# A change to a kernel

A Trainium2 kernel in raw Bass. Each change is traced through the code before it is run; then its result is given, and at the end why.

## The inputs

From the reference program:

~~~python
kernel_name = 'mk_hybrid_d1_jaxref_r8_64bb93'
~~~

The reference program's inputs, by name, type and shape:

~~~text
L0_attn_a_x: float32 [8, 512, 128]
L0_attn_a_Wq: float32 [128, 128]
L0_attn_a_Wk: float32 [128, 128]
L0_attn_a_Wv: float32 [128, 128]
L0_attn_a_Wb: float32 [16, 128]
L0_attn_a_Wo: float32 [128, 128]
L0_attn_a_conv_q: float32 [128, 4]
L0_attn_a_conv_k: float32 [128, 4]
L0_attn_a_conv_v: float32 [128, 4]
L0_attn_a_o_norm_w: float32 [8]
L0_attn_b_Wq: float32 [128, 128]
L0_attn_b_Wk: float32 [128, 128]
L0_attn_b_Wv: float32 [128, 128]
L0_attn_b_Wo: float32 [128, 128]
L0_attn_b_bo: float32 [128]
L0_ffn_Wg: float32 [128, 8]
L0_ffn_W1: float32 [8, 128, 256]
L0_ffn_W2: float32 [8, 256, 128]
~~~

## The kernel

This version passes the check below. Parts that the changes do not touch are left out, as marked.

~~~python
from contextlib import ExitStack
import concourse.bass as bass
from concourse import mybir
F32 = mybir.dt.float32
F32R = mybir.dt.float32r
ALU = mybir.AluOpType
ACT = mybir.ActivationFunctionType
AX_X = mybir.AxisListType.X
B, L, D = 8, 512, 128
H, HD = 16, 8
KC = 4
E, FF = 8, 256
EV = E // 2
CH = 64
NCH = L // CH
NT = B * CH
J = NT // 128
BS = 4
NB = CH // BS
O_GROUPS = ((0, 6), (6, 12), (12, NB))
PAIRS = BS * (BS - 1) // 2
FC = FF // 128
HV = HD + 1
# ... lines 24 to 26 left out
def due(count):
    return not isinstance(count, int) or count > 0
def held(eng, count):
    return count if isinstance(count, int) else eng.snap(eng.to_reg(count))
def bc(ap, axis, n):
    ap = ap.unsqueeze(axis)
    shape = list(ap.shape)
    shape[axis] = n
    return ap.to_broadcast(shape)
def build(nc, d, out):
    with ExitStack() as ctx:
        def sb(name, shape, dtype=F32):
            return ctx.enter_context(nc.sbuf_tensor(name, shape, dtype))
        def sem(name):
            return ctx.enter_context(nc.semaphore(name))
# ... lines 42 to 48 stand in the diff
        wtap_h = sb("wtap_h", [128, 3 * KC + 1, D], F32R)
        wtap_l = sb("wtap_l", [128, 3 * KC + 1, D], F32R)
# ... lines 51 to 60 left out
        w2 = sb("w2", [128, E, FC, D])
# ... lines 62 to 83 left out
        pin = sb("pin", [128, 2, HD, CH])
# ... lines 85 to 87 left out
        wv = sb("wv", [128, 2 * HD, CH])
# ... lines 89 to 92 left out
        prod = prod_mem[:].rearrange("p (n m e j) -> p n m e j", n=NB, m=HD, e=HV)
# ... lines 94 to 96 left out
        hist = hist_mem[:].rearrange("p (n m d s) -> p n m d s", n=NB + 1, m=HD, d=HD)
# ... lines 98 to 113 left out
        xf = sb("xf", [128, J, D])
        xfT = sb("xfT", [128, NT])
# ... lines 116 to 123 stand in the diff
        pick = sb("pick", [128, J, E])
        psum = sb("psum", [128, J])
        rsum = sb("rsum", [128, J])
        gate = sb("gate", [128, J, E])
        gate_now = sb("gate_now", [128, J, E])
# ... lines 129 to 150 left out
        lin_at = [slice(oq_size + NT * k, oq_size + NT * (k + 1)) for k in range(3)]
        lin = oq_mem[:, lin_at[0]].rearrange("p (j d) -> p j d", j=J)
        linT = oq_mem[:, lin_at[1]]
# ... lines 154 to 161 stand in the diff
        s_beta = nc.dram_tensor("s_beta", [NCH, B, H, CH], F32, kind="Internal").ap()
        s_o = nc.dram_tensor("s_o", [B, H, HD, CH], F32, kind="Internal").ap()
# ... lines 164 to 175 left out
        beta_ready, silu_ready = sem("beta_ready"), sem("silu_ready")
        squared, norms, norm_max = sem("squared"), sem("norms"), sem("norm_max")
# ... lines 178 to 184 stand in the diff
        o_squared, o_norms, o_log = sem("o_squared"), sem("o_norms"), sem("o_log")
        o_rnorm, on_ready, o_projected = sem("o_rnorm"), sem("on_ready"), sem("o_projected")
# ... lines 187 to 190 left out
        routed, route, lsub_ready = sem("routed"), sem("route"), sem("lsub_ready")
        pexp_ready, gate_ready, gate_taken = sem("pexp_ready"), sem("gate_ready"), sem("gate_taken")
        z_ready, hid_ready, y_part = sem("z_ready"), sem("hid_ready"), sem("y_part")
        even_scaled, odd_scaled = sem("even_scaled"), sem("odd_scaled")
        added, odd_added = sem("added"), sem("odd_added")
# ... lines 196 to 204 left out
        x3_ready = sem("x3_ready")
        psum_inv = sem("psum_inv")
# ... lines 207 to 223 stand in the diff
        @block.sync
        def _(sp):
            def load_x(c):
                taken = held(sp, J * c)
                sp.wait_ge(go, 1)
                if due(taken):
                    sp.wait_ge(xn_ready, taken)
                sp.dma_start(x_in[:].rearrange("p j d -> p (j d)"), d["x"][c]).then_inc(x_loaded, 16)
            def pairs_out(c):
# ... lines 233 to 238 left out
                    sp.dma_start(s_qkv[c, z].rearrange("b p t -> p b t"),
                                 qkv[:, z, :].rearrange("p (b t) -> p b t", b=B)).then_inc(qkv_stored, 16)
# ... lines 241 to 251 stand in the diff
                                 s_qkv[c, z + 1].rearrange("b (h d) t -> (b h) (d t)", h=H)).then_inc(kv_loaded, 16)
                sp.dma_start(beta_p[:], s_beta[c].rearrange("b h t -> (b h) t")).then_inc(kv_loaded, 16)
            def q_in(c):
                last, matched, stored = held(sp, c), held(sp, 3 * c), held(sp, 16 * 4 * (c + 1))
                sp.wait_ge(go, 1)
                sp.wait_ge(qkv_stored, stored)
                if due(last):
                    sp.wait_ge(q_turned, last)
                    sp.wait_ge(qk_products, matched)
                sp.dma_start(q_p[:].rearrange("p d t -> p (d t)"),
                             s_qkv[c, 0].rearrange("b (h d) t -> (b h) (d t)", h=H)).then_inc(q_loaded, 16)
            def heads_out(c):
                last, this, stored = held(sp, c), held(sp, NG * (c + 1)), held(sp, 16 * (c + 1))
# ... lines 265 to 270 left out
                sp.wait_ge(o_stored, stored)
# ... lines 272 to 284 left out
            def load_mid(c):
                last, stored = held(sp, c), held(sp, 16 * (c + 1))
# ... lines 287 to 349 left out
        def _(pool):
# ... lines 351 to 362 left out
            tt = nc.gpsimd.tensor_tensor
            keys, values = wv[:, 0:HD], wv[:, HD:2 * HD]
            by_step = wv[:].rearrange("p f (n j) -> p f j n", j=BS)
            k_step = pin[:, 0].rearrange("p d (n j) -> p d j n", j=BS)
            q_step = q_p[:].rearrange("p d (n j) -> p d j n", j=BS)
            turned = q_t[:].rearrange("p (n j) d -> p n j d", j=BS)
            def delta_keys(c):
# ... lines 370 to 376 stand in the diff
                    last = tt(kk[:, :, FIRST[i]:FIRST[i + 1]], by_step[:, 0:HD, i + 1:], bc(k_step[:, :, i], 2, BS - 1 - i),
                              ALU.mult)
                    last.then_inc(pre, 1)
                tt(values, pin[:, 1], bc(beta_p[:], 1, HD), ALU.mult).then_inc(pre, 1)
            def delta_solve(c):
                base = PRE_OPS * c + 2 + BS - 1
                pool.wait_ge(kdot_ready, c + 1)
                for i in range(BS - 1):
                    part = wv_part[:, :, 0:BS - 1 - i]
                    pool.wait_ge(pre, base + 2 * i)
                    tt(part, bc(by_step[:, :, i], 2, BS - 1 - i), bc(kdot[:, FIRST[i]:FIRST[i + 1]], 1, 2 * HD), ALU.mult
                       ).then_inc(pre, 1)
                    pool.wait_ge(pre, base + 2 * i + 1)
                    tt(by_step[:, :, i + 1:], by_step[:, :, i + 1:], part, ALU.subtract).then_inc(pre, 1)
            def delta_queries(c):
# ... lines 392 to 395 left out
                tt(qk[:, :, 0], q_step[:, :, 0], k_step[:, :, 0], ALU.mult).then_inc(qk_products, 1)
                tt(qk[:, :, 1:3], bc(q_step[:, :, 1], 2, 2), k_step[:, :, 2:4], ALU.mult).then_inc(qk_products, 1)
                tt(qk[:, :, 3], q_step[:, :, 2], k_step[:, :, 3], ALU.mult).then_inc(qk_products, 1)
            def delta_outputs(c, g):
                first, end = O_GROUPS[g]
                n, at = slice(first, end), GROUP_OPS * (NG * c + g)
# ... lines 402 to 432 left out
            def step1(i, ahead=True, moe=True):
                if ahead:
                    delta_keys(i + 1)
                if not moe:
                    delta_outputs(i, 0)
                if ahead:
                    delta_solve(i + 1)
                if moe:
                    delta_outputs(i, 0)
                    moe_add(i - 2, 3)
                if ahead:
                    delta_queries(i + 1)
                delta_outputs(i, 1)
                if moe:
                    moe_add(i - 2, 5)
                    moe_finish(i - 2)
                delta_outputs(i, 2)
# ... lines 450 to 466 left out
        def _(act):
            def norm_rows(src, dst, neg_mean, square_sum, rstd, c, mean_ready, centred, squared, log, ready, done):
# ... lines 469 to 479 left out
                nc.scalar.activation(rstd[:], square_sum[:], ACT.Ln, bias=eps_ln[:], scale=1.0 / D).then_inc(log, 1)
                act.wait_ge(log, c + 1)
                nc.scalar.activation(rstd[:], rstd[:], ACT.Exp, scale=-0.5).then_inc(ready, 1)
                act.wait_ge(ready, c + 1)
                for j in range(J):
                    nc.scalar.activation(dst[:, j], dst[:, j], ACT.Copy, scale=rstd[:, j:j + 1]).then_inc(done, 1)
# ... lines 486 to 493 left out
            def lin_rstd(c):
# ... lines 495 to 497 left out
                nc.scalar.activation(rstd[:], rstd[:], ACT.Exp, scale=-0.5).then_inc(rstd_ready, 1)
            def delta_turn(c):
                act.wait_ge(q_loaded, 16 * (c + 1))
# ... lines 501 to 506 stand in the diff
                    act.wait_ge(projected, 4 * c)
                if not first:
                    for x in (xnT_h, xnT_l):
                        nc.scalar.copy(x[:, :, 0:KC - 1], x[:, :, CH:CH + KC - 1]).then_inc(halo_kept, 1)
                    act.wait_ge(halo_kept, 2 * c)
                nc.scalar.copy(xnT_h[:, :, KC - 1:], bank[:, tb, :].rearrange("p (b t) -> p b t", b=B)
                               ).then_inc(xnT_ready, 1)
            def prep_sigmoid(c, z):
                src = bank[:, (QB, KB, QB)[z], :]
                act.wait_ge(projected, 4 * c + z + 1)
                nc.scalar.activation(sig[:, z], src, ACT.Exp, scale=-1.0).then_inc(sig_exp, 1)
                act.wait_ge(sig_exp, 3 * c + z + 1)
                nc.scalar.activation(sig[:, z], sig[:, z], ACT.Ln, bias=one_col[:]).then_inc(sig_log, 1)
                act.wait_ge(sig_log, 3 * c + z + 1)
                nc.scalar.activation(sig[:, z], sig[:, z], ACT.Exp, scale=-1.0).then_inc(sig_ready, 1)
            def prep_beta(c):
# ... lines 523 to 525 left out
                nc.scalar.activation(beta_T[:], bank[0:H, KB, :], ACT.Exp, scale=-1.0).then_inc(beta_exp, 1)
# ... lines 527 to 529 left out
                nc.scalar.activation(beta_T[:], beta_T[:], ACT.Exp, scale=-1.0).then_inc(beta_ready, 1)
# ... lines 531 to 558 left out
            def moe_exp(n):
                act.wait_ge(lsub_ready, n + 1)
                nc.scalar.activation(pexp[:].rearrange("p j e -> p (j e)"), lsub[:].rearrange("p j e -> p (j e)"),
                                     ACT.Exp).then_inc(pexp_ready, 1)
            def moe_split(n):
                act.wait_ge(xfT_ready, n + 1)
                if due(FC * E * n):
                    act.wait_ge(z_ready, FC * E * n)
                nc.scalar.copy(xT_h[:], xfT[:]).then_inc(xT_ready, 1)
            def moe_expert(n, e):
                if due(E * n + e - 1):
                    act.wait_ge(y_part, E * n + e - 1)
                for f in range(FC):
                    act.wait_ge(z_ready, FC * (E * n + e) + f + 1)
                    nc.scalar.activation(hid[:, e % 2, f], bank[:, ZB + f, :], ACT.Relu).then_inc(hid_ready, 1)
# ... lines 574 to 579 left out
            def moe_scale(n, e, wide=True):
                act.wait_ge(y_part, E * n + e + 1)
                if e < 2:
                    act.wait_ge(gate_taken, n + 1)
                if e % 2 == 0:
                    if due(EV * n + e // 2):
                        act.wait_ge(added, EV * n + e // 2)
# ... lines 587 to 589 left out
                elif e > 3:
                    act.wait_ge(odd_added, EV * n + e // 2 - 1)
                for j in range(J):
                    last = nc.scalar.activation((x_odd if e == 1 else y_odd if e % 2 else y_even)[:, j],
# ... lines 594 to 615 stand in the diff
                if moe:
                    moe_expert(n, 3)
# ... lines 618 to 644 stand in the diff
                    prep_norm(c)
            def lin_xT(c):
# ... lines 647 to 649 left out
                nc.scalar.copy(linT, bank[:, TB, :]).then_inc(xnT_ready, 1)
# ... lines 651 to 669 left out
            def lin_outT(c):
                act.wait_ge(lin_transposed, c + 1)
                nc.scalar.copy(linT, bank[:, MB, :]).then_inc(linT_ready, 1)
# ... lines 673 to 677 left out
            nc.scalar.copy(wtap_h[:], wtap).then_inc(taps_split, 1)
# ... lines 679 to 685 left out
            prep_xnT(1, tb=TB)
            prep_norm(0)
            for z in range(3):
                prep_sigmoid(1, z)
            prep_beta(1)
            prep_square(1)
# ... lines 692 to 704 stand in the diff
                moe_scale(n - 1, 7)
                if lin:
                    lin_v(i)
                moe_expert(n, 1)
# ... lines 709 to 734 left out
                if pre:
                    lin_exp(i + 1)
                if lin:
                    moe_exp(n + 1)
                else:
                    moe_scale(n, 7)
# ... lines 741 to 747 stand in the diff
            moe_scale(n, 0)
            moe_scale(n, 1)
            moe_expert(n, 3)
            lin_xT(0)
            moe_scale(n, 2)
            moe_expert(n, 4)
# ... lines 754 to 773 left out
        def _(pe):
# ... lines 775 to 789 left out
            def prep_project(c, z):
                if z == 0:
                    pe.wait_ge(xnT_ready, c + 1)
                    pe.wait_ge(xnT_rest, c + 1)
                if z < 2:
                    if due(c):
                        pe.wait_ge(qk_ready, 2 * c)
                else:
                    pe.wait_ge(silu_ready, 3 * c + 1)
                split_matmul(bank[:, (QB, KB, QB)[z], :],
                             [(KC * z + k, slice(k, k + CH)) for k in range(KC)]).then_inc(projected, 1)
            def prep_beta(c):
                pe.wait_ge(silu_ready, 3 * c + 2)
                split_matmul(bank[:, KB, :], [(3 * KC, slice(KC - 1, KC - 1 + CH))]).then_inc(projected, 1)
# ... lines 804 to 810 left out
            def out_norms(c):
                pe.wait_ge(o_squared, c + 1)
                if due(c):
                    pe.wait_ge(routed, c)
                if due(c):
                    pe.wait_ge(lsub_ready, c)
                nc.tensor.matmul(bank[:, MB, :], ones_block[:], osq[:], start=True, stop=True).then_inc(o_norms, 1)
            def out_project(c):
                pe.wait_ge(on_ready, c + 1)
                for j in range(J):
                    last = nc.tensor.matmul(bank[:, MB, 128 * j:128 * j + 128], on[:, 128 * j:128 * j + 128], wo_n[:],
# ... lines 822 to 834 left out
            def moe_up(n, e):
                if e == 0:
                    pe.wait_ge(xT_ready, n + 1)
                    pe.wait_ge(xT_rest, n + 1)
                for f in range(FC):
                    if due(FC * (E * n + e - 1) + f + 1):
                        pe.wait_ge(hid_ready, FC * (E * n + e - 1) + f + 1)
                    part = slice(128 * f, 128 * f + 128)
                    nc.tensor.matmul(bank[:, ZB + f, :], w1_h[:, e, part], xT_h[:], start=True, stop=False)
                    nc.tensor.matmul(bank[:, ZB + f, :], w1_h[:, e, part], xT_l[:], start=False, stop=False)
                    nc.tensor.matmul(bank[:, ZB + f, :], w1_l[:, e, part], xT_h[:], start=False, stop=True
                                     ).then_inc(z_ready, 1)
            def moe_down(n, e, wide=True, first=False):
                pe.wait_ge(hid_ready, FC * (E * n + e + 1))
                if e % 2 == 0 and wide and not first:
                    pe.wait_ge(even_scaled, scaled_even(n) + e // 2)
                elif e % 2 == 0:
                    if due(EV * n + e // 2):
                        pe.wait_ge(odd_scaled, EV * n + e // 2)
                elif not wide:
                    pe.wait_ge(added, EV * n + e // 2 + 1)
                elif first:
                    pe.wait_ge(step, 4 * NB * NCH)
                elif due(EV * n + e // 2):
                    pe.wait_ge(odd_scaled, EV * n + e // 2)
                for j in range(J):
                    tokens = slice(128 * j, 128 * j + 128)
                    for f in range(FC):
                        last = nc.tensor.matmul(bank[:, y_bank(e, wide), tokens], hid[:, e % 2, f, tokens], w2[:, e, f],
                                                start=(f == 0), stop=(f == FC - 1))
                last.then_inc(y_part, 1)
            def moe_expert(n, e, wide=True, first=False):
                moe_up(n, e)
                if e >= 1:
# ... lines 869 to 896 stand in the diff
                if moe:
# ... lines 898 to 907 stand in the diff
                    moe_down(n, E - 1, wide=False)
# ... lines 909 to 911 left out
            prep_transpose(0, tb=TB)
# ... lines 913 to 931 left out
            def lin_project(c):
# ... lines 933 to 938 left out
                for b in range(B):
                    for par in range(2):
                        last = nc.tensor.matmul(bank[64 * par:64 * par + 64, TB, 64 * b:64 * b + 64],
                                                linT[:, CH * b:CH * b + CH], wv_b[:, par], start=True, stop=True)
                last.then_inc(v_projected, 1)
            def lin_ktok(c):
                pe.wait_ge(phi_ready, 3 * c + 2)
                pe.wait_ge(lsub_ready, NCH + c)
                for half in range(2):
                    if half == 1:
                        pe.wait_ge(v_ready, 2 * (c + 1))
                    for q in range(4):
                        b = 4 * half + q
                        last = nc.tensor.transpose(bank[:, (MB, TB)[half], 128 * q:128 * q + 128],
                                                   phi_k[:, b].rearrange("p r t -> p (r t)"), ident[:])
                    last.then_inc(k_transposed, 1)
            def lin_scores(c, j):
                if j == 0:
                    taken = held(pe, c + 1)
                    pe.wait_ge(go, 1)
                    pe.wait_ge(qbd_ready, taken)
# ... lines 960 to 1079 left out
        def _(dve):
            tt, ts, stt, red = (nc.vector.tensor_tensor, nc.vector.tensor_scalar, nc.vector.scalar_tensor_tensor,
# ... lines 1082 to 1090 left out
            def normed(dst, src, mvt, r, j, done):
                ts(dst[:, j], src[:, j], mvt[:, j, 0:1], r[:, j:j + 1], ALU.subtract, ALU.mult).then_inc(done, 1)
# ... lines 1093 to 1096 left out
            def prep_silu(c, z):
                dve.wait_ge(sig_ready, 3 * c + z + 1)
                if z == 0:
                    if due(16 * 4 * c):
                        dve.wait_ge(qkv_stored, 16 * 4 * c)
                tt(qkv[:, z], bank[:, (QB, KB, QB)[z], :], sig[:, z], ALU.mult).then_inc(silu_ready, 1)
            def prep_qk(c):
                dve.wait_ge(norm_ready, c + 1)
# ... lines 1105 to 1138 stand in the diff
            def delta_kdot(c):
                dve.wait_ge(pre, PRE_OPS * c + BS)
                red(kdot[:], kk[:].rearrange("p d k n -> p k n d"), AX_X, ALU.add).then_inc(kdot_ready, 1)
            def delta_qdot(c):
                dve.wait_ge(qk_products, 3 * (c + 1))
                red(qdot[:, 0], qk[:, :, 0].rearrange("p d n -> p n d"), AX_X, ALU.add).then_inc(qdot_ready, 1)
                red(qdot[:, 1:], qk[:, :, 1:].rearrange("p d k n -> p k n d"), AX_X, ALU.add).then_inc(qdot_plain, 1)
            def delta_qdot_sign(c):
                dve.wait_ge(qdot_plain, c + 1)
                ts(qdot[:, 1:], qdot[:, 1:], -1.0, None, ALU.mult).then_inc(qdot_ready, 1)
            def delta_sum(c, g):
                first, end = O_GROUPS[g]
                dve.wait_ge(o_part, GROUP_OPS * (NG * c + g + 1))
# ... lines 1152 to 1155 left out
                red(o_p[:, :, BS * first:BS * end].rearrange("p m t -> p t m"),
                    oq_mem[:, oq_size * (g % 2):oq_size * (g % 2) + (end - first) * BS * HD * (HD + 1)].rearrange(
                        "p (t m d) -> p t m d", m=HD, d=HD + 1), AX_X, ALU.add).then_inc(o_summed, 1)
            def out_on(c):
                dve.wait_ge(o_rnorm, c + 1)
                tt(on[:], o_T[:], bank[:, MB, :], ALU.mult).then_inc(on_ready, 1)
            def out_residual(c):
                dve.wait_ge(o_projected, c + 1)
                dve.wait_ge(xr_loaded, 16 * (c + 1))
                tt(x_r[:], x_r[:], bank[:, MB, :].rearrange("p (j d) -> p j d", j=J), ALU.add).then_inc(xr_ready, 1)
# ... lines 1166 to 1171 left out
            def moe_logits(n):
                dve.wait_ge(routed, n + 1)
                lp = bank[:, MB, 0:J * E].rearrange("p (j e) -> p j e", j=J)
                nc.vector.tensor_copy(logit[:], lp).then_inc(route, 1)
                red(lmax[:], lp, AX_X, ALU.max).then_inc(route, 1)
# ... lines 1177 to 1207 stand in the diff
                moe_ties(n)
                moe_ranks(n)
            def moe_gate(n):
                moe_pick(n)
                moe_pick_sum(n)
                moe_pick_inverse(n)
                moe_weights(n)
# ... lines 1215 to 1234 stand in the diff
                last.then_inc(added, 1)
            def moe_add(n, e, src=x2):
                dve.wait_ge(even_scaled, scaled_even(n) + e // 2 + 1)
                if e:
                    dve.wait_ge(added, EV * n + e // 2)
                elif due(EV * n):
                    dve.wait_ge(odd_added, EV * n)
                tt(x2[:], y_even[:], src if src is x3 else src[:], ALU.add).then_inc(added, 1)
            dve.wait_ge(prep_loaded, 16 * PREP_W)
            tt(wtap[:, 0:3 * KC].rearrange("p (z k) f -> p z k f", k=KC), bc(wqkv[:], 2, KC),
               wtap[:, 0:3 * KC].rearrange("p (z k) f -> p z k f", k=KC), ALU.mult).then_inc(taps_scaled, 1)
            dve.wait_ge(pool_ready, POOL_ALL)
            dve.wait_ge(taps_split, 1)
            tt(wtap_l[:], wtap, wtap_h[:].bitcast(F32), ALU.subtract).then_inc(taps_split, 1)
            def between(i, blk, gap, prep, out, moe, ahead):
# ... lines 1250 to 1303 stand in the diff
                    delta_products(i, blk, first)
                    between(i, blk, 0, prep, out, moe, ahead)
                    delta_u(i, blk)
                    between(i, blk, 1, prep, out, moe, ahead)
                    delta_outer(i, blk)
                    between(i, blk, 2, prep, out, moe, ahead)
                    delta_state(i, blk)
                    between(i, blk, 3, prep, out, moe, ahead)
# ... lines 1312 to 1321 left out
            tt(w1_l[:], w1, w1_h[:].bitcast(F32), ALU.subtract).then_inc(w1_split, 1)
            ts(wo_n[:], wo_a[:], onorm[:], None, ALU.mult).then_inc(taps_ready, 1)
# ... lines 1324 to 1354 left out
            def lin_att(c, j):
# ... lines 1356 to 1358 left out
                tt(att[:, j % 2].rearrange("p r b i t -> p (r b i) t"),
                   bank[:, QB:QB + 2, :].rearrange("p r (n t) -> p (r n) t", t=CH),
                   bc(causal[:], 1, 16), ALU.mult).then_inc(att_ready, 1)
            def lin_out(c, j):
                dve.wait_ge(numer, J * c + j + 1)
                src = bank[:, (TB, MB)[j % 2], 0:H * HV].rearrange("p (h e) -> p h e", h=H)
                ts(den[:, j], src[:, :, HD], LIN_EPS, None, ALU.add).then_inc(den_ready, 1)
# ... lines 1366 to 1370 left out
            def lin_state(c):
                dve.wait_ge(state_parts, c + 1)
                for k in range(3):
                    nb = min(3, B - 3 * k)
                    tt(dstate[:, 3 * k:3 * k + nb].rearrange("p b h e -> p b (h e)"),
                       bank[:, k, 0:nb * H * HV].rearrange("p (b f) -> p b f", b=nb),
                       bc(state_mask[:].rearrange("p h e -> p (h e)"), 1, nb), ALU.mult).then_inc(state_masked, 1)
                dve.wait_ge(state_masked, 3 * (c + 1))
                tt(state[:], state[:], dstate, ALU.add).then_inc(state_ready, 1)
            def lin_residual(c):
                dve.wait_ge(lin_projected, c + 1)
                dve.wait_ge(kept, c + 1)
                if due(c):
                    dve.wait_ge(added, EV * (NCH + c - 1) + 1)
                tt(x3, x_keep[:], bank[:, MB, :].rearrange("p (j d) -> p j d", j=J), ALU.add).then_inc(x3_ready, 1)
                dve.wait_ge(x3_ready, c + 1)
                stats(x3, bn6f, mvf, bnf_done, mvf_ready, c)
            def lin_keep(c):
                if due(c):
                    dve.wait_ge(x3_ready, c)
# ... lines 1391 to 1397 stand in the diff
                if lin:
# ... lines 1399 to 1429 left out
                if pre:
                    lin_phi(i + 1)
# ... lines 1432 to 1440 stand in the diff
            lin_keep(0)
# ... lines 1442 to 1458 left out
def kernel(**inputs):
# ... lines 1460 to 1470 left out
    arrays = {
# ... lines 1472 to 1476 left out
        "onorm": np.tile(a("attn_a_o_norm_w"), H)[:, None],
# ... lines 1478 to 1480 left out
        "bo_rows": np.broadcast_to(a("attn_b_bo")[None], (128, D)),
        "wg": a("ffn_Wg"),
        "w1": a("ffn_W1").transpose(1, 0, 2),
        "w2": a("ffn_W2").reshape(E, FC, 128, D).transpose(2, 0, 1, 3),
# ... lines 1485 to 1491 stand in the diff
    arrays = {k: np.ascontiguousarray(v) for k, v in arrays.items()}
# ... lines 1493 to 1500 left out
~~~

## The check

Each version is built for the chip and then run in the instruction-level simulator with its race detector on. The run must end, and the outputs must be finite and agree with the reference within bounds. A version can fail by a data race, a semaphore race, a deadlock, NaN or inf, wrong values, a read of memory that it has not written, or a refusal by the build. The simulator fills memory that was never written with NaN and refuses most reads of bytes that still belong to an earlier tile.

## Change 1, to the kernel above

~~~diff
--- before.py
+++ after.py
@@ -42,7 +42,6 @@
         ident = sb("ident", [128, 128])
         ones_block = sb("ones_block", [128, 128])
         causal = sb("causal", [128, CH])
-        lower = sb("lower", [128, E, E])
         state_mask = sb("state_mask", [128, H, HV])
         head_mask = sb("head_mask", [128, HD])
         wqkv = sb("wqkv", [128, 3, D])
@@ -116,8 +115,9 @@
         logit = sb("logit", [128, J, E])
         lmax = sb("lmax", [128, J])
         lsub = sb("lsub", [128, J, E])
-        beaten = sb("beaten", [128, J, E, 2, E])
-        above, same = beaten[:, :, :, 0], beaten[:, :, :, 1]
+        beaten = sb("beaten", [128, J, E * E + E])
+        above = beaten[:, :, 0:E * E].rearrange("p j (e f) -> p j e f", e=E)
+        beside = beaten[:].rearrange("p j (b k) -> p j b k", b=EV)[:, :, :, E]
         rank = sb("rank", [128, J, E])
         chosen = sb("chosen", [128, J, E])
         pexp = sb("pexp", [128, J, E])
@@ -154,8 +154,8 @@
         x3 = oq_mem[:, lin_at[2]].rearrange("p (j d) -> p j d", j=J)
         bank = ctx.enter_context(nc.psum_tensor("bank", [128, 8, 512], F32))
         TB, QB, KB, MB, XB, ZB, YB = 0, 1, 2, 3, 4, 5, 7
-        k_now = bank[:, TB, :].rearrange("p (d t) -> p d t", d=HD)
-        nw = bank[:, YB, :].rearrange("p (d t) -> p d t", d=HD)
+        nw, k_now = [[bank[:, at, HD * CH // 2 * part:HD * CH // 2 * (part + 1)].rearrange("p (d t) -> p d t", d=HD)
+                      for at in (TB, YB)] for part in range(2)]
         def y_bank(e, wide):
             return YB if wide and e % 2 else XB
         s_qkv = nc.dram_tensor("s_qkv", [NCH, 3, B, D, CH], F32, kind="Internal").ap()
@@ -178,7 +178,7 @@
         norm_log, norm_ready, qk_ready = sem("norm_log"), sem("norm_ready"), sem("qk_ready")
         qkv_stored, kv_loaded, q_loaded = sem("qkv_stored"), sem("kv_loaded"), sem("q_loaded")
         pre, kdot_ready, q_turned = sem("pre"), sem("kdot_ready"), sem("q_turned")
-        taken, step, o_part = sem("taken"), sem("step"), sem("o_part")
+        taken, staged, step, o_part = sem("taken"), sem("staged"), sem("step"), sem("o_part")
         qk_products, qdot_plain, qdot_ready = sem("qk_products"), sem("qdot_plain"), sem("qdot_ready")
         oq_cleared, o_summed = sem("oq_cleared"), sem("o_summed")
         o_stored, o_loaded = sem("o_stored"), sem("o_loaded")
@@ -207,17 +207,17 @@
         WEIGHTS = [(ident[:], d["ident"]), (wqkv[:], d["wqkv"]), (wtap[:, 0:3 * KC], d["conv"]), (wtap[:, 3 * KC], d["wbeta"]),
                    (ones_block[:], d["ones_block"]),
                    (w1, d["w1"]), (wo_a[:], d["wo_a"]), (onorm[:], d["onorm"]), (wg[:], d["wg"]),
-                   (lower[:], d["lower"]), (w2[:], d["w2"]), (causal[:], d["causal"]),
+                   (w2[:], d["w2"]), (causal[:], d["causal"]),
                    (state_mask[:], d["state_mask"]), (head_mask[:], d["head_mask"]), (wqk_b[:], d["wqk_b"]),
                    (wv_b[:], d["wv_b"]), (wo_b[:], d["wo_b"]), (bo_rows[:], d["bo_rows"])]
         PREP_W = 5
         POOL_ALL = 10
-        TAKES = 4
+        HALF = CH // 2
         FIRST = [i * (BS - 1) - i * (i - 1) // 2 for i in range(BS)]
         PRE_OPS = 2 + (BS - 1) + 2 * (BS - 1)
         GROUP_OPS = BS + 5
         NG = len(O_GROUPS)
-        ROUTE_OPS = 8
+        ROUTE_OPS = 10
         def scaled_even(n):
             return EV * (n - NCH + 2)
         block = ctx.enter_context(nc.Block())
@@ -241,11 +241,11 @@
                 sp.dma_start(s_beta[c].rearrange("b h t -> h b t"),
                              beta_T[:].rearrange("h (b t) -> h b t", b=B)).then_inc(qkv_stored, 16)
             def pairs_in(c):
-                stored, last, matched = held(sp, 16 * 4 * (c + 1)), held(sp, TAKES * c), held(sp, 3 * c)
+                stored, last, matched = held(sp, 16 * 4 * (c + 1)), held(sp, 6 * c), held(sp, 3 * c)
                 sp.wait_ge(go, 1)
                 sp.wait_ge(qkv_stored, stored)
                 if due(last):
-                    sp.wait_ge(taken, last)
+                    sp.wait_ge(staged, last)
                     sp.wait_ge(qk_products, matched)
                 for z in range(2):
                     sp.dma_start(pin[:, z].rearrange("p d t -> p (d t)"),
@@ -370,7 +370,7 @@
                 base = PRE_OPS * c
                 pool.wait_ge(kv_loaded, 16 * 3 * (c + 1))
                 if due(c):
-                    pool.wait_ge(taken, TAKES * c)
+                    pool.wait_ge(staged, 6 * c)
                 tt(keys, pin[:, 0], bc(beta_p[:], 1, HD), ALU.mult).then_inc(pre, 1)
                 pool.wait_ge(pre, base + 1)
                 for i in range(BS - 1):
@@ -501,6 +501,20 @@
                 if due(c):
                     act.wait_ge(o_part, NG * GROUP_OPS * c)
                 nc.scalar.copy(q_t[:].rearrange("p t d -> p d t"), q_p[:]).then_inc(q_turned, 1)
+            def delta_stage(c, late):
+                if late:
+                    if due(c):
+                        act.wait_ge(step, 4 * NB * c - 1)
+                else:
+                    act.wait_ge(pre, PRE_OPS * (c + 1))
+                    if due(c):
+                        act.wait_ge(step, 4 * (NB * c - NB // 2) - 1)
+                t = slice(HALF * late, HALF * late + HALF)
+                n = slice(NB // 2 * late, NB // 2 * late + NB // 2)
+                nc.scalar.activation(nw[late], wv[:, 0:HD, t], ACT.Copy, scale=-1.0).then_inc(staged, 1)
+                nc.scalar.copy(prod[:, n, :, HD].rearrange("p n m j -> p m n j"),
+                               wv[:, HD:2 * HD, t].rearrange("p m (n j) -> p m n j", j=BS)).then_inc(staged, 1)
+                nc.scalar.copy(k_now[late], pin[:, 0, :, t]).then_inc(staged, 1)
             def prep_xnT(c, first=False, tb=KB):
                 act.wait_ge(xn_transposed, c + 1)
                 if due(4 * c):
@@ -594,22 +608,24 @@
                                                 bank[:, y_bank(e, wide), 128 * j:128 * j + 128], ACT.Copy,
                                                 scale=gate_now[:, j, e:e + 1])
                 last.then_inc((even_scaled, odd_scaled)[e % 2], 1)
-            def step1(i, prep=True, out=True, moe=True, tail=True):
+            def step1(i, prep=True, out=True, moe=True, tail=True, ahead=True):
                 c, o, n = i + 2, i - 1, i - 2
                 if moe:
                     moe_expert(n, 0)
                     if tail:
                         moe_scale(n - 1, 7, wide=False)
-                    moe_exp(n)
                     moe_expert(n, 1)
                 if prep:
                     prep_xn(c)
+                delta_stage(i, True)
                 if moe:
                     moe_expert(n, 2)
                 if prep:
                     prep_xnT(c)
                 if moe:
                     moe_scale(n, 1, wide=False)
+                if prep:
+                    prep_sigmoid(c, 0)
                 if out:
                     out_square(o)
                 delta_turn(i)
@@ -618,27 +634,29 @@
                 if out:
                     out_norm(o)
                 if prep:
-                    prep_sigmoid(c, 0)
+                    prep_sigmoid(c, 1)
                 if moe:
                     moe_expert(n, 4)
                     moe_scale(n, 3, wide=False)
-                if prep:
-                    prep_sigmoid(c, 1)
-                if moe:
-                    moe_expert(n, 5)
                 if out:
                     moe_xf(o)
                 if moe:
+                    moe_expert(n, 5)
+                if prep:
+                    prep_sigmoid(c, 2)
+                if ahead:
+                    delta_stage(i + 1, False)
+                if moe:
                     moe_expert(n, 6)
                     moe_scale(n, 5, wide=False)
-                if prep:
-                    prep_sigmoid(c, 2)
                 if out:
                     moe_xfT(o)
                     moe_split(o)
                 if prep:
                     prep_square(c)
                     prep_beta(c)
+                if out:
+                    moe_exp(o)
                 if moe:
                     moe_expert(n, 7)
                 if prep:
@@ -692,13 +710,14 @@
             act.wait_ge(w_loaded, 16 * (len(WEIGHTS) - PREP_W))
             nc.scalar.copy(w1_h[:], w1).then_inc(w1_split, 1)
             prep_norm(1)
+            delta_stage(0, False)
             step1(0, out=False, moe=False)
             step1(1, moe=False)
             step1(2, tail=False)
             with act.Fori(3, NCH - 2) as i:
                 step1(i)
             step1(NCH - 2, prep=False)
-            step1(NCH - 1, prep=False)
+            step1(NCH - 1, prep=False, ahead=False)
             def step2(i, lin=True, pre=True):
                 n = NCH + i - 1
                 moe_expert(n, 0)
@@ -741,7 +760,6 @@
             o, n = NCH - 1, NCH - 2
             moe_expert(n, 0)
             moe_scale(n - 1, 7, wide=False)
-            moe_exp(n)
             moe_expert(n, 1)
             lin_rstd(0)
             moe_expert(n, 2)
@@ -869,28 +887,29 @@
                     moe_down(n, e - 1, wide, first and e <= 2)
             def step1(i, prep=True, out=True, moe=True):
                 c, o, n = i + 2, i - 1, i - 2
-                for e in range(3):
-                    if moe:
-                        moe_expert(n, e, wide=False)
+                if moe:
+                    moe_expert(n, 0, wide=False)
+                    moe_expert(n, 1, wide=False)
+                    moe_up(n, 2)
                 if prep:
                     prep_transpose(c)
+                    prep_project(c, 0)
+                if moe:
+                    moe_down(n, 1, wide=False)
                 if out:
                     out_norms(o)
                 if moe:
                     moe_expert(n, 3, wide=False)
                 if prep:
-                    prep_project(c, 0)
-                if moe:
-                    moe_expert(n, 4, wide=False)
+                    prep_project(c, 1)
                 if out:
                     out_project(o)
-                if prep:
-                    prep_project(c, 1)
-                if moe:
-                    moe_expert(n, 5, wide=False)
+                if moe:
+                    moe_expert(n, 4, wide=False)
                 if prep:
                     prep_project(c, 2)
                 if moe:
+                    moe_expert(n, 5, wide=False)
                     moe_up(n, 6)
                 if out:
                     moe_transpose(o)
@@ -898,10 +917,10 @@
                     moe_down(n, 5, wide=False)
                 if prep:
                     prep_beta(c)
-                if moe:
-                    moe_expert(n, 7, wide=False)
                 if out:
                     moe_route(o)
+                if moe:
+                    moe_expert(n, 7, wide=False)
                 if prep:
                     prep_norms(c)
                 if moe:
@@ -1105,34 +1124,35 @@
                 stt(qkv[:, 0], qkv[:, 0], QSCALE, bank[:, QB, :], ALU.mult, ALU.mult).then_inc(qk_ready, 1)
                 tt(qkv[:, 1], qkv[:, 1], bank[:, KB, :], ALU.mult).then_inc(qk_ready, 1)
             def delta_take(c, first=False):
-                dve.wait_ge(pre, PRE_OPS * (c + 1))
-                if not first:
-                    dve.wait_ge(step, 4 * NB * c)
-                red(prod[:, :, :, HD].rearrange("p n m j -> p m n j"),
-                    wv[:, HD:2 * HD].rearrange("p m (n j) -> p m n j", j=BS).unsqueeze(4), AX_X, ALU.add).then_inc(taken, 1)
-                ts(nw, wv[:, 0:HD], -1.0, None, ALU.mult).then_inc(taken, 1)
                 if first:
                     nc.vector.memset(hist[:, 0, :, :, BS], 0.0).then_inc(taken, 1)
                 else:
+                    dve.wait_ge(step, 4 * NB * c)
                     dve.wait_ge(o_part, GROUP_OPS * (NG * (c - 1) + 1))
                     red(hist[:, 0, :, :, BS], hist[:, NB, :, :, BS].unsqueeze(3), AX_X, ALU.add).then_inc(taken, 1)
-                nc.vector.tensor_copy(k_now, pin[:, 0]).then_inc(taken, 1)
-                dve.wait_ge(taken, TAKES * (c + 1))
+                dve.wait_ge(taken, c + 1)
             def delta_products(c, n, first=False):
-                t = slice(BS * n, BS * n + BS)
+                t = slice(BS * (n % (NB // 2)), BS * (n % (NB // 2)) + BS)
                 for g, (begin, _) in enumerate(O_GROUPS):
                     if g and n == begin - 1 and not first:
                         dve.wait_ge(o_part, GROUP_OPS * (NG * (c - 1) + g + 1))
                 if n:
                     dve.wait_ge(step, 4 * (NB * c + n))
-                tt(prod[:, n, :, 0:HD], bc(hist[:, n, :, :, BS], 3, BS), bc(nw[:, :, t], 1, HD),
+                if n in (0, NB // 2):
+                    dve.wait_ge(staged, 6 * c + (4 if n else 1))
+                tt(prod[:, n, :, 0:HD], bc(hist[:, n, :, :, BS], 3, BS), bc(nw[2 * n // NB][:, :, t], 1, HD),
                    ALU.mult).then_inc(step, 1)
             def delta_u(c, n):
                 dve.wait_ge(step, 4 * (NB * c + n) + 1)
+                if n in (0, NB // 2):
+                    dve.wait_ge(staged, 6 * c + (5 if n else 2))
                 red(u[:, n], prod[:, n].rearrange("p m e j -> p m j e"), AX_X, ALU.add).then_inc(step, 1)
             def delta_outer(c, n):
+                t = slice(BS * (n % (NB // 2)), BS * (n % (NB // 2)) + BS)
                 dve.wait_ge(step, 4 * (NB * c + n) + 2)
-                tt(hist[:, n, :, :, 0:BS], bc(u[:, n], 2, HD), bc(k_now[:, :, BS * n:BS * n + BS], 1, HD), ALU.mult).then_inc(step, 1)
+                if n in (0, NB // 2):
+                    dve.wait_ge(staged, 6 * c + (6 if n else 3))
+                tt(hist[:, n, :, :, 0:BS], bc(u[:, n], 2, HD), bc(k_now[2 * n // NB][:, :, t], 1, HD), ALU.mult).then_inc(step, 1)
             def delta_state(c, n):
                 dve.wait_ge(step, 4 * (NB * c + n) + 3)
                 red(hist[:, n + 1, :, :, BS], hist[:, n], AX_X, ALU.add).then_inc(step, 1)
@@ -1177,31 +1197,38 @@
             def moe_above(n):
                 dve.wait_ge(route, ROUTE_OPS * n + 2)
                 lp = bank[:, MB, 0:J * E].rearrange("p (j e) -> p j e", j=J)
-                other, own = bc(logit[:], 2, E), bc(lp, 3, E)
-                tt(above, other, own, ALU.is_gt).then_inc(route, 1)
-                tt(same, other, own, ALU.is_equal).then_inc(route, 1)
+                tt(above, bc(logit[:], 2, E), bc(lp, 3, E), ALU.is_gt).then_inc(route, 1)
                 tt(lsub[:], lp, bc(lmax[:], 2, E), ALU.subtract).then_inc(lsub_ready, 1)
             def moe_ties(n):
-                dve.wait_ge(route, ROUTE_OPS * n + 4)
-                tt(same, same, bc(lower[:], 1, J), ALU.mult).then_inc(route, 1)
+                dve.wait_ge(route, ROUTE_OPS * n + 3)
+                lp = bank[:, MB, 0:J * E].rearrange("p (j e) -> p j e", j=J)
+                tt(above[:, :, 4:8, 0:4], bc(logit[:, :, 0:4], 2, 4), bc(lp[:, :, 4:8], 3, 4), ALU.is_ge).then_inc(route, 1)
+                for b in (0, 4):
+                    tt(above[:, :, b + 2:b + 4, b:b + 2], bc(logit[:, :, b:b + 2], 2, 2), bc(lp[:, :, b + 2:b + 4], 3, 2),
+                       ALU.is_ge).then_inc(route, 1)
+                tt(beside, logit[:, :, 0::2], lp[:, :, 1::2], ALU.is_ge).then_inc(route, 1)
             def moe_ranks(n):
-                dve.wait_ge(route, ROUTE_OPS * n + 5)
-                red(rank[:], beaten[:].rearrange("p j e k f -> p j e (k f)"), AX_X, ALU.add).then_inc(route, 1)
+                dve.wait_ge(route, ROUTE_OPS * n + 7)
+                red(rank[:], above, AX_X, ALU.add).then_inc(route, 1)
             def moe_pick(n):
                 dve.wait_ge(pexp_ready, n + 1)
-                dve.wait_ge(route, ROUTE_OPS * n + 6)
+                dve.wait_ge(route, ROUTE_OPS * n + 8)
                 stt(pick[:], rank[:], 1.5, pexp[:], ALU.is_lt, ALU.mult).then_inc(route, 1)
             def moe_pick_sum(n):
-                dve.wait_ge(route, ROUTE_OPS * n + 7)
+                dve.wait_ge(route, ROUTE_OPS * n + 9)
                 red(psum[:], pick[:], AX_X, ALU.add).then_inc(route, 1)
             def moe_pick_inverse(n):
-                dve.wait_ge(route, ROUTE_OPS * n + 8)
+                dve.wait_ge(route, ROUTE_OPS * n + 10)
                 nc.vector.reciprocal(rsum[:], psum[:]).then_inc(psum_inv, 1)
             def moe_weights(n):
                 dve.wait_ge(psum_inv, n + 1)
-                if due(n):
-                    dve.wait_ge(gate_taken, n)
+                dve.wait_ge(gate_taken, n)
                 tt(gate[:], pick[:], bc(rsum[:], 2, E), ALU.mult).then_inc(gate_ready, 1)
+            def moe_weights_now(n):
+                dve.wait_ge(psum_inv, n + 1)
+                if due(EV * n):
+                    dve.wait_ge(odd_scaled, EV * n)
+                tt(gate_now[:], pick[:], bc(rsum[:], 2, E), ALU.mult).then_inc(gate_taken, 1)
             def moe_rank(n):
                 moe_logits(n)
                 moe_above(n)
@@ -1215,20 +1242,20 @@
             def moe_split(n):
                 dve.wait_ge(xT_ready, n + 1)
                 tt(xT_l[:], xfT[:], xT_h[:].bitcast(F32), ALU.subtract).then_inc(xT_rest, 1)
-            def moe_take(n, late=False):
-                dve.wait_ge(gate_ready, n + 1)
-                if due(EV * n):
-                    dve.wait_ge(odd_scaled, EV * n)
-                if late:
-                    dve.wait_ge(even_scaled, scaled_even(n))
+            def moe_take(n):
+                dve.wait_ge(gate_ready, n - NCH + 2)
+                dve.wait_ge(odd_scaled, EV * n)
+                dve.wait_ge(even_scaled, scaled_even(n))
                 nc.vector.tensor_copy(gate_now[:], gate[:]).then_inc(gate_taken, 1)
                 dve.wait_ge(gate_taken, n + 1)
             def moe_mix(n, e):
                 dve.wait_ge(y_part, E * n + e + 1)
                 if e:
                     dve.wait_ge(added, EV * n + e // 2)
-                elif due(EV * n):
-                    dve.wait_ge(odd_added, EV * n)
+                else:
+                    dve.wait_ge(gate_taken, n + 1)
+                    if due(EV * n):
+                        dve.wait_ge(odd_added, EV * n)
                 for j in range(J):
                     last = stt(x2[:, j], bank[:, XB, 128 * j:128 * j + 128], gate_now[:, j, e:e + 1],
                                (x2 if e else x_r)[:, j], ALU.mult, ALU.add)
@@ -1250,54 +1277,50 @@
                 c, o, n = i + 2, i - 1, i - 2
                 at = (blk, gap)
                 if prep:
-                    if at == (3, 2):
+                    if at == (1, 3):
                         prep_xnT_rest(c)
-                    elif out and at in ((7, 0), (9, 2), (13, 2)):
-                        prep_silu(c, (7, 9, 13).index(blk))
-                    elif not out and at in ((5, 2), (8, 0), (10, 0)):
-                        prep_silu(c, (5, 8, 10).index(blk))
+                    elif at in ((5, 0), (7, 3), (11, 0)):
+                        prep_silu(c, (5, 7, 11).index(blk))
                     elif at == (15, 3):
                         prep_qk(c)
                 if moe:
-                    if at == (0, 0):
-                        moe_ranks(n)
-                    elif at == (0, 1):
-                        moe_pick(n)
-                    elif at == (0, 2):
-                        moe_pick_sum(n)
-                    elif at == (0, 3):
-                        moe_pick_inverse(n)
-                    elif at == (1, 0):
-                        moe_weights(n)
-                    elif at == (1, 1):
-                        moe_take(n)
-                    elif at in ((2, 2), (6, 0), (9, 0), (14, 1)):
-                        moe_mix(n, 2 * (2, 6, 9, 14).index(blk))
-                if ahead and at == ((5, 0) if moe else (8, 2)):
+                    if at == (0, 3):
+                        moe_weights_now(n)
+                    elif at in ((1, 0), (6, 1), (10, 1), (14, 0)):
+                        moe_mix(n, 2 * (1, 6, 10, 14).index(blk))
+                if ahead and at == (4, 2):
                     delta_kdot(i + 1)
-                if at == (4, 2):
+                if at == (3, 0):
                     delta_qdot(i)
-                elif at == (4, 3):
+                elif at == (3, 1):
                     delta_qdot_sign(i)
-                elif at == (13, 0):
+                elif at == (12, 0):
                     delta_sum(i, 0)
                 if out:
-                    if at == (1, 3):
+                    if at == (1, 2):
                         delta_sum(o, 1)
-                    elif at == (2, 0):
+                    elif at == (2, 1):
                         delta_sum(o, 2)
                     elif at == (5, 2):
                         out_on(o)
-                    elif at == (7, 2):
+                    elif at == (7, 1):
                         out_residual(o)
+                    elif at == (12, 3):
+                        moe_split(o)
+                    elif at == (13, 2):
+                        moe_logits(o)
+                    elif at == (13, 3):
+                        moe_above(o)
+                    elif at == (14, 1):
+                        moe_ties(o)
                     elif at == (14, 3):
-                        moe_split(o)
+                        moe_ranks(o)
+                    elif at == (15, 0):
+                        moe_pick(o)
                     elif at == (15, 1):
-                        moe_logits(o)
+                        moe_pick_sum(o)
                     elif at == (15, 2):
-                        moe_above(o)
-                    elif at == (15, 3):
-                        moe_ties(o)
+                        moe_pick_inverse(o)
             def step1(i, prep=True, out=True, moe=True, ahead=True, first=False):
                 delta_take(i, first)
                 for blk in range(NB):
@@ -1391,7 +1414,7 @@
                 tt(x_keep[:], x_b[:], bc(bo_rows[:], 1, J), ALU.add).then_inc(kept, 1)
             def step2(i, lin=True, pre=True, src=x3):
                 n = NCH + i - 1
-                moe_take(n, late=True)
+                moe_take(n)
                 if lin:
                     lin_att(i, 0)
                 moe_add(n, 0, src)
@@ -1432,9 +1455,7 @@
                 if lin:
                     moe_gate(n + 1)
             o, n = NCH - 1, NCH - 2
-            moe_ranks(n)
-            moe_gate(n)
-            moe_take(n)
+            moe_weights_now(n)
             lin_pre(0)
             delta_sum(o, 1)
             lin_xn(0)
@@ -1485,7 +1506,6 @@
         "ident": np.eye(128, dtype=f),
         "ones_block": (p[:, None] // HD == p[None] // HD).astype(f),
         "causal": (p[:, None] % CH <= np.arange(CH)[None]).astype(f),
-        "lower": np.broadcast_to((np.arange(E)[None] < np.arange(E)[:, None]).astype(f), (128, E, E)),
         "state_mask": np.broadcast_to((p[:, None, None] // HD == np.arange(H)[None, :, None]), (128, H, HV)).astype(f),
         "head_mask": (p[:, None] // HD % HD == np.arange(HD)[None]).astype(f),
     }
~~~

### Trace

1. Hunks in order.
- `lower` is dropped. `beaten` becomes [128,4,72] with views `above` and `beside`.
- `nw` and `k_now` are split into halves over banks TB and YB.
- New semaphore `staged`; `TAKES` goes, `HALF` comes, `ROUTE_OPS` is 10.
- `pairs_in` and `delta_keys` wait on `staged`.
- ACT gains `delta_stage`, writing TB, YB and `prod[..., HD]`. ACT and PE step orders move.
- DVE `delta_take` shrinks; products, u and outer wait on `staged`.
- Routing is rewritten in ten ops, with `moe_weights_now` and a new `moe_take` count. The `between` slots move.
- The tail drops `moe_exp(n)`, `moe_ranks(n)` and `moe_gate(n)`. The host array `lower` goes.

2. Half layout. The outer comprehension runs over `part`, so `nw` = [TB 0:256, YB 0:256] and `k_now` = [TB 256:512, YB 256:512]. Each is [128,8,32]. `2 * n // NB` gives 0 for n=0..7 and 1 for 8..15; `t` is 0:4 up to 28:32. The indices agree with `slice(HALF * late, ...)`. The DVE operations take one PSUM input each, and the ACT PSUM writes are fp32.

3. `staged` counts. Chunk c early gives 6c+1..3 and late gives 6c+4..6. ACT order is stage(0,False), stage(0,True), stage(1,False), stage(1,True), so the counter is monotone on a FIFO engine. DVE waits 6c+1, +2, +3 at n=0 and +4, +5, +6 at n=8, matching nw, prod, k_now. Chunk 3, block 8 needs 22, which is nw late. The last step passes `ahead=False`, giving 6*NCH.

4. Can ACT overwrite a half still read? Early stage of chunk i+1 waits `4*(NB*(i+1)-8)-1` = 64i+31, which is delta_outer of block 7. Its u read (64i+30) is done too, so TB and prod[0:8] are free. Late stage waits 64c-1, outer of block 15 in the previous chunk. DVE is then on TB or not yet there. No TB or YB bank conflict arises between ACT and DVE.

5. Does late staging read finished `wv`? It has no `pre` wait, but the early stage of the same chunk waited `PRE_OPS * (c + 1)` on the same engine. Pool rewrites `wv` only after `staged` 6c, and `pairs_in` rewrites `pin` after `staged` 6c and `qk_products` 3c. That closes reuse.

6. First trip: `prod` is written by ACT before DVE's step. `w1` and `wtap` are views whose home is left out. If `w1` lay in `prod_mem`, `tt(w1_l[:], w1, ...)` on DVE would need to precede stage(0,False). The stage waits `pre` 11, which follows kdot(0) on DVE; where kdot(0) stands is not printed. This remains open.

7. Deadlock, middle trip. ACT late stage needs outer 15 of i-1, whose DVE prerequisites (`moe_exp`, early stage) are issued by ACT earlier. Pool keys(i+1) then gets `staged` 6(i+1) and loads; kdot at (4,2) needs `pre` 11(i+1)+4, keys only. Solve(i+1) follows, with outputs(i,0) before it when moe is off; that needs blocks 0 to 5 and `q_turned`, which ACT issues before the early stage. The early stage then passes.

8. MoE chain, middle trip.
- mix(n,0) at (1,0) needs down(n,0) and `gate_taken` n+1 from (0,3). That needs `odd_scaled` 4n, which is ACT scale(n-1,7), standing before the late stage.
- PE down(n,1) waits `added` 4n+1. It stands after project(c,0), which needs `xnT_rest` at (1,3); DVE reaches that without down(n,1).
- silu 0 at (5,0) needs sigmoid 0, before out_square on ACT. out_norms(o) on PE needs sums at (1,2) and (2,1).
- mix(n,2) at (6,1) needs down 2. out_project needs out_on at (5,2).
- mix(n,4) at (10,1) needs down 4, after project(c,2), whose silu wait is (5,0).
- logits at (13,2) needs moe_route, placed before expert 7. ACT moe_exp blocks until (13,3), but nothing DVE needs before (13,3) follows it.
- mix(n,6) at (14,0) needs down 6, which needs hid 6 and scale 5, both issued before moe_exp.
No cycle is visible; parts of the SP order are left out.

9. Routing values. `beside` has b=4, k=18, element 8: flat 18b+8. Pair (e=2b+1, f=2b) is 8(2b+1)+2b = 18b+8, the same. The blocks (4:8,0:4), (2:4,0:2), (6:8,4:6) and `beside` cover all pairs f<e with is_ge; the rest keep is_gt. This equals the former tie rule. Counts: 2 logits, 1 above, 4 ties = 7, ranks 8, pick 9, sum 10. Waits 2, 3, 7, 8, 9, 10 fit.

10. MB lifetime. Formerly the reads of `lp` all stood before or at the `lsub_ready` increment. Now `moe_ties` reads `lp` in MB after it. Of DVE's routing increments, `out_norms` waits `lsub_ready` only. In step1, out_norms(c) also waits `o_squared` c+1, which rests on `delta_sum(o, 2)` at (2,1) of the next step. DVE has by then waited `route` +7 in ranks, so ties is finished. That path is ordered.

11. MB in the second phase. `lin_ktok(c)` writes MB after `phi_ready` 3c+2 and `lsub_ready` NCH+c. In step2 the printed end is `lin_phi(i + 1)` followed at once by `moe_gate(n + 1)`, so rank(n+1) stands before phi(i+1), and phi implies ties is over if DVE makes those increments. For c=0 the order of lin_phi(0) and moe_rank(NCH-1) in the tail is left out, as are the PE instructions before ktok(0). If phi(0) stood first, ties could meet the PE write. This suspicion is possible, not shown.

12. Gates. weights_now(n) brings `gate_taken` to n+1 up to NCH-1. moe_weights(NCH-1) waits NCH-1, and moe_take(NCH-1) waits `gate_ready` 1 and `even_scaled` 4; all are reachable. WAR on gate_now is held by `odd_scaled` 4n for ACT; DVE's own mixes are behind later step waits. `pexp` for NCH-2 comes from moe_exp(o) in step1(NCH-1), so removing the tail one is consistent. `pexp` and `lsub` reuse is ordered by lsub_ready and pick.

13. YB in the tail: the first odd down waits `step` 4*NB*NCH, so the late half is dead. TB dies earlier than before, so old guards on it remain sufficient.

14. Weighing. Every printed count, layout and cycle closes. The riskiest new access is ties reading MB after `lsub_ready`; in step1 it is closed by `pe.wait_ge(o_squared, c + 1)`, and in the tail it depends on unprinted order. Second is ACT's first write into prod. The forecast is a pass, with a data race as the main alternative.

Verdict before the run: it passes the check (chance of passing: 69 in 100).

### Result

The version failed with a data race.

~~~text
PsumBankConflict: PSUM bank conflict (core 0): DVE READ(bank) and the earlier Activation WRITE(bank) both use PSUM bank 0, partitions 0-31, and nothing orders them: the earlier instruction is Activation instruction #77 and engine DVE is only synchronized with Activation instructions through #75.
Prior Instruction I-1074 : ACT TensorCopy out=[dt.float32@bank_set+256:[[4096, 128], [1, 256]]] in=[dt.float32@pin_set:[[1024, 128], [64, 8], [1, 32]]]  update:S[staged]++1
Current Instruction I-5370 : DVE TensorTensor wait:S[staged]>=1 out=[dt.float32@prod_mem_set:[[4608, 128], [36, 8], [1, 32]]] in=[dt.float32@hist_mem_set+4:[[5440, 128], [5, 64], [0, 4]], dt.float32@bank_set:[[4096, 128], [0, 8], [32, 8], [1, 4]]] op=AluOpType.mult  update:S[step]++1
  Fi
~~~

## Trying a fix

The printed part of the message, cut after "Fi", shows Activation #77 writing `k_now[0]` at bank 0, offset 256, while DVE reads `nw[0]` at offset 0. DVE waits only `staged` >= 1, which covers #75, the `nw` activation. In `delta_stage` the order is `nw`, `prod`, `k_now`, so the second write to the bank is increment 3. The change's line `dve.wait_ge(staged, 6 * c + (4 if n else 1))` in `delta_products` set this off. The columns are disjoint, but the Trainium skill's PSUM page forbids two engines in one bank and quadrant at once. Block 8 repeats the slip in YB: it waits 6c+4, while `k_now[1]` is 6c+6. Both bank writes must precede the first product. Staging `k_now` second lets products wait 6c+2 or 6c+5, and `prod`, first needed by `delta_u`, comes last.

~~~diff
--- before.py
+++ after.py
@@ -513,7 +513,7 @@
                 n = slice(NB // 2 * late, NB // 2 * late + NB // 2)
                 nc.scalar.activation(nw[late], wv[:, 0:HD, t], ACT.Copy, scale=-1.0).then_inc(staged, 1)
+                nc.scalar.copy(k_now[late], pin[:, 0, :, t]).then_inc(staged, 1)
                 nc.scalar.copy(prod[:, n, :, HD].rearrange("p n m j -> p m n j"),
                                wv[:, HD:2 * HD, t].rearrange("p m (n j) -> p m n j", j=BS)).then_inc(staged, 1)
-                nc.scalar.copy(k_now[late], pin[:, 0, :, t]).then_inc(staged, 1)
             def prep_xnT(c, first=False, tb=KB):
                 act.wait_ge(xn_transposed, c + 1)
@@ -1140,5 +1140,5 @@
                     dve.wait_ge(step, 4 * (NB * c + n))
                 if n in (0, NB // 2):
-                    dve.wait_ge(staged, 6 * c + (4 if n else 1))
+                    dve.wait_ge(staged, 6 * c + (5 if n else 2))
                 tt(prod[:, n, :, 0:HD], bc(hist[:, n, :, :, BS], 3, BS), bc(nw[2 * n // NB][:, :, t], 1, HD),
                    ALU.mult).then_inc(step, 1)
@@ -1146,5 +1146,5 @@
                 dve.wait_ge(step, 4 * (NB * c + n) + 1)
                 if n in (0, NB // 2):
-                    dve.wait_ge(staged, 6 * c + (5 if n else 2))
+                    dve.wait_ge(staged, 6 * c + (6 if n else 3))
                 red(u[:, n], prod[:, n].rearrange("p m e j -> p m j e"), AX_X, ALU.add).then_inc(step, 1)
             def delta_outer(c, n):
~~~

Products now start after both staging writes to their bank, and `delta_u` waits 3 or 6 for `prod`. The wait in `delta_outer` is already met. Each chunk still adds six, so the waits in `pairs_in` and `delta_keys` keep their meaning. The three writes are issued together without waits between them, so no cycle is added. What remains is a hidden second fault: the tail's use of MB after `lsub_ready`, or left-out guards on TB. Those keep the chance below certainty. Chance of passing: 80 in 100.

The patched version failed with a data race.

~~~text
PsumBankConflict: PSUM bank conflict (core 0): PE WRITE(bank) and the earlier DVE READ(bank) both use PSUM bank 3, partitions 0-31, and nothing orders them: the earlier instruction is DVE instruction #875 and engine PE is only synchronized with DVE instructions through #871. Two engines may not access one 2048-byte PSUM bank within the same 32-partition quadrant at the same time, reads included and whether or not their bytes overlap (here partitions 0-127 on DVE and 0-127 on PE): the bank is one single-ported RAM per partition and the hardware does not arbitrate. On trn2 the NEFF runs to completion and NRT reports TRAINIUM_NC_ERROR_TYPE_PSUM_COLLISION (NRT_EXEC_COMPLETED_WITH_ERR, code 1004), a colliding read can return corrupted data and a colliding Activation or DVE write is mostly dropped; measured for every pairing of a PE write, an Activation read or write and a DVE read or write in one block, clean across quadrants and across banks. Order the two with a semaphore wait, or put them on different banks. (neuron-cc's scheduler fences such pairs, in a pass concourse does not run; Ti
~~~

### A second try, on top of the first

The first fault is gone, and a second one that it hid now shows: PE writes bank 3, MB, knowing DVE only through #871 while DVE read #875 is open. Steps 10 and 11 suspected this. In `moe_rank`, the `lsub` subtraction carries `lsub_ready`, and the four operations of `moe_ties` follow at once. With it as #871, `beside` is #875, which likely places the fault in the tail, where `lin_ktok(0)` waits `lsub_ready` NCH and transposes into MB. The change's `lp` reads in `moe_ties` set it off, since `lsub_ready` formerly came with the last MB read. Every MB writer that trusts it needs that meaning back. `logit` already holds a copy of `lp`, so comparing `logit` with itself ends those reads, alters no value and moves no increment, whereas a later `lsub_ready` could block an unprinted waiter.

~~~diff
--- before.py
+++ after.py
@@ -1202,10 +1202,9 @@
             def moe_ties(n):
                 dve.wait_ge(route, ROUTE_OPS * n + 3)
-                lp = bank[:, MB, 0:J * E].rearrange("p (j e) -> p j e", j=J)
-                tt(above[:, :, 4:8, 0:4], bc(logit[:, :, 0:4], 2, 4), bc(lp[:, :, 4:8], 3, 4), ALU.is_ge).then_inc(route, 1)
+                tt(above[:, :, 4:8, 0:4], bc(logit[:, :, 0:4], 2, 4), bc(logit[:, :, 4:8], 3, 4), ALU.is_ge).then_inc(route, 1)
                 for b in (0, 4):
-                    tt(above[:, :, b + 2:b + 4, b:b + 2], bc(logit[:, :, b:b + 2], 2, 2), bc(lp[:, :, b + 2:b + 4], 3, 2),
+                    tt(above[:, :, b + 2:b + 4, b:b + 2], bc(logit[:, :, b:b + 2], 2, 2), bc(logit[:, :, b + 2:b + 4], 3, 2),
                        ALU.is_ge).then_inc(route, 1)
-                tt(beside, logit[:, :, 0::2], lp[:, :, 1::2], ALU.is_ge).then_inc(route, 1)
+                tt(beside, logit[:, :, 0::2], logit[:, :, 1::2], ALU.is_ge).then_inc(route, 1)
             def moe_ranks(n):
                 dve.wait_ge(route, ROUTE_OPS * n + 7)
~~~

The `lsub` subtraction is again the last MB read of the routing, so each wait on `lsub_ready` covers them all. `logit` is complete at the `route` wait of +2, is fp32 like the bank and starts at partition 0 on both sides, so the ties compare the same values. Counts and positions stay, which adds no deadlock. A further race in the left-out tail, on TB or the gates, is the remaining risk. Chance of passing: 84 in 100.

The patched version passed the check.

The last run confirms that both conflicts are gone; the patched version was not run on a chip. The patch cures both. It gives up the tie compares' bank read, and the first product of each half now also waits for the `k_now` copy. "Steps 10 and 11 suspected this" is false: step 10 ended "That path is ordered". So is "Every MB writer that trusts it needs that meaning back": `out_norms` also waits `o_squared`. Placing the fault in `lin_ktok(0)` rests on left-out lines.

## Why change 1 failed

The deciding rule is the Trainium skill's PSUM page: two engines must be ordered per bank and 32-partition quadrant, reads included, so disjoint columns do not help. Before the change DVE itself wrote `nw` and `k_now` and waited for all of `taken`.

The late half has the same short count, but in steps with `prep` another wait covers it: `prep_silu` at (5, 0) waits for `sig_ready` from `prep_sigmoid(c, 0)`, which ACT issues after `delta_stage(i, True)`. In the last two steps `out_on` at (5, 2) waits for `o_rnorm`, and ACT calls `out_norm` after the late stage too, though its body is left out.

The second fault follows the same rule: an increment covers only the DVE work up to it, so a read that DVE issues after `lsub_ready` is open to a PE write that waits for no more.

On a chip the page gives `PSUM_COLLISION`, status 1004 and mostly wrong read data whenever the accesses overlap. The code permits that overlap; how often it happens is not run.

The trace in hindsight. Step 4 is wrong: "No TB or YB bank conflict arises between ACT and DVE." It tested only whether ACT's next staging could overwrite a half still in use. It never compared the first DVE read with ACT's remaining writes to that bank. Step 3 made the slip easy by matching counts 1, 2, 3 to `nw`, `prod`, `k_now` as byte dependencies. Step 2 had already written down that TB holds both `nw` and `k_now`, so the conflict was visible before the run.

Step 14's "Every printed count, layout and cycle closes" therefore falls as well, and its first-ranked risk was not the first fault.

That risk, `moe_ties` reading MB after `lsub_ready`, was real all the same: the second run shows a PE write of MB against such a DVE read. Step 11 left it as "possible, not shown". Step 10's ordered path through `o_squared` holds for `out_norms` in `step1`. Reading `logit` for both sides of the compare removes the question without any left-out line.

To carry over. When a change packs two operands into one PSUM bank and another engine fills them with separately counted copies, check that the waits before the reader's first read cover, directly or through another wait, every write of the batch to that bank and quadrant that does not itself wait for that read, not just the write of the bytes it reads. When a change adds a read of a bank, check that the increment which releases the bank still comes with or after the last read, or that each later access to that bank and quadrant by another engine, reads included, is ordered after that read by another wait, as `out_norms` is by `o_squared`.
